# Second staging buffer for the split Q and K parts in the projection stage, with the store waits adjusted to match

A Trainium2 kernel in raw Bass, reviewed for correctness before it was run.

## The reference

~~~python
import numpy as np
import jax
import jax.numpy as jnp
def _softmax(x, axis=-1):
    return jax.nn.softmax(x, axis=axis)
def _gelu(x):
    return jax.nn.gelu(x, approximate=True)
def _silu(x):
    return jax.nn.silu(x)
def _sigmoid(x):
    return jax.nn.sigmoid(x)
def _layernorm(x, axis=-1, eps=1e-05):
    m = jnp.mean(x, axis=axis, keepdims=True)
    v = jnp.var(x, axis=axis, keepdims=True)
    return (x - m) / jnp.sqrt(v + eps)
def _scatter_add(tgt, idx, src, axis=0):
    return tgt.at[idx].add(src)
def _segment_sum(src, seg, n):
    return jax.ops.segment_sum(src, seg, n)
kernel_name = 'mk_macaron_d1_jaxref_r4_0c7779'
def setup_inputs(seed: int=0):
    np.random.seed(seed)
    _w = jnp.asarray
    def _L0_attn_setup():
        import math
        import jax, jax.numpy as jnp
        import numpy as np
        D_MODEL = 256
        N_HEADS = 16
        D_K = D_MODEL // N_HEADS
        D_C = 64
        B, S = (2, 512)
        key = jax.random.key(seed)
        ks = jax.random.split(key, 7)
        sd = lambda fan_in: 1.0 / math.sqrt(fan_in)
        return {'x': jax.random.normal(ks[0], (B, S, D_MODEL), dtype=jnp.float32), 'W_dq': jax.random.uniform(ks[1], (D_MODEL, D_C), minval=-sd(D_MODEL), maxval=sd(D_MODEL), dtype=jnp.float32), 'W_uq': jax.random.uniform(ks[2], (D_C, N_HEADS * D_K), minval=-sd(D_C), maxval=sd(D_C), dtype=jnp.float32), 'W_dkv': jax.random.uniform(ks[3], (D_MODEL, D_C), minval=-sd(D_MODEL), maxval=sd(D_MODEL), dtype=jnp.float32), 'W_uk': jax.random.uniform(ks[4], (D_C, N_HEADS * D_K), minval=-sd(D_C), maxval=sd(D_C), dtype=jnp.float32), 'W_uv': jax.random.uniform(ks[5], (D_C, N_HEADS * D_K), minval=-sd(D_C), maxval=sd(D_C), dtype=jnp.float32), 'W_o': jax.random.uniform(ks[6], (N_HEADS * D_K, D_MODEL), minval=-sd(N_HEADS * D_K), maxval=sd(N_HEADS * D_K), dtype=jnp.float32)}
    _L0_attn_in = _L0_attn_setup()
    def _L0_ffn_setup():
        import jax, jax.numpy as jnp
        import numpy as np
        E = 8
        K = 2
        S = 1
        THRESHOLD = 0.7
        NORM_TOPK = True
        H = 256
        F = 256
        B, SEQ = (2, 256)
        key = jax.random.key(seed)
        k1, k2, k3, k4, k5 = jax.random.split(key, 5)
        hidden_states = jax.random.normal(k1, (B, SEQ, H), jnp.float32)
        gate_weight = jax.random.normal(k2, (E, H), jnp.float32) * 0.02
        gate_up_proj = jax.random.normal(k3, (E, 2 * F, H), jnp.float32) * 0.02
        down_proj = jax.random.normal(k4, (E, H, F), jnp.float32) * 0.02
        sim = jax.random.uniform(k5, (E, E), jnp.float32)
        sim = (sim + sim.T) / 2.0
        sim = sim.at[jnp.arange(E), jnp.arange(E)].set(1.0)
        return {'hidden_states': hidden_states, 'gate_weight': gate_weight, 'gate_up_proj': gate_up_proj, 'down_proj': down_proj, 'similarity_matrix': sim}
    _L0_ffn_in = _L0_ffn_setup()
    _d = {'L0_attn_x': _L0_attn_in['x'], 'L0_attn_W_dq': _L0_attn_in['W_dq'], 'L0_attn_W_uq': _L0_attn_in['W_uq'], 'L0_attn_W_dkv': _L0_attn_in['W_dkv'], 'L0_attn_W_uk': _L0_attn_in['W_uk'], 'L0_attn_W_uv': _L0_attn_in['W_uv'], 'L0_attn_W_o': _L0_attn_in['W_o'], 'L0_ffn_gate_weight': _L0_ffn_in['gate_weight'], 'L0_ffn_gate_up_proj': _L0_ffn_in['gate_up_proj'], 'L0_ffn_down_proj': _L0_ffn_in['down_proj'], 'L0_ffn_similarity_matrix': _L0_ffn_in['similarity_matrix']}
    _x0 = _d['L0_attn_x']
    _d['L0_attn_x'] = jax.random.normal(jax.random.fold_in(jax.random.key(seed), 1), (4, 1024, 256), dtype=_x0.dtype)
    del _x0
    return _d
def reference(L0_attn_x, L0_attn_W_dq, L0_attn_W_uq, L0_attn_W_dkv, L0_attn_W_uk, L0_attn_W_uv, L0_attn_W_o, L0_ffn_gate_weight, L0_ffn_gate_up_proj, L0_ffn_down_proj, L0_ffn_similarity_matrix):
    def _L0_attn_ref(x, W_dq, W_uq, W_dkv, W_uk, W_uv, W_o):
        import math
        import jax, jax.numpy as jnp
        import numpy as np
        D_MODEL = 256
        N_HEADS = 16
        D_K = D_MODEL // N_HEADS
        D_C = 64
        B, S = (2, 512)
        Bx, Sx, _ = x.shape
        c_q = x @ W_dq
        Q = (c_q @ W_uq).reshape(Bx, Sx, N_HEADS, D_K)
        c_kv = x @ W_dkv
        K = (c_kv @ W_uk).reshape(Bx, Sx, N_HEADS, D_K)
        V = (c_kv @ W_uv).reshape(Bx, Sx, N_HEADS, D_K)
        scores = jnp.einsum('bqhd,bkhd->bhqk', Q, K) / math.sqrt(D_K)
        causal = jnp.tril(jnp.ones((Sx, Sx), dtype=bool))
        scores = jnp.where(causal, scores, -jnp.inf)
        attn = jax.nn.softmax(scores, axis=-1)
        out = jnp.einsum('bhqk,bkhd->bqhd', attn, V).reshape(Bx, Sx, N_HEADS * D_K)
        return out @ W_o
    def _L0_ffn_ref(hidden_states, gate_weight, gate_up_proj, down_proj, similarity_matrix):
        import jax, jax.numpy as jnp
        import numpy as np
        E = 8
        K = 2
        S = 1
        THRESHOLD = 0.7
        NORM_TOPK = True
        H = 256
        F = 256
        B, SEQ = (2, 256)
        b, s, h = hidden_states.shape
        x = hidden_states.reshape(-1, h)
        N = x.shape[0]
        logits = x @ gate_weight.T
        probs = jax.nn.softmax(logits.astype(jnp.float32), axis=-1)
        top_w, top_i = jax.lax.top_k(probs, K)
        if NORM_TOPK:
            top_w = top_w / jnp.clip(jnp.sum(top_w, -1, keepdims=True), 1e-12)
        primary_mask = jnp.zeros((E,), bool).at[top_i[:, :S].reshape(-1)].set(True)
        sim = jnp.where(primary_mask[None, :], similarity_matrix.astype(jnp.float32), -jnp.inf)
        best_j = jnp.argmax(sim, axis=-1)
        best_sim = jnp.max(sim, axis=-1)
        ids = jnp.arange(E)
        expert_map = jnp.where(~primary_mask & (best_sim >= THRESHOLD), best_j, ids)
        rerouted = expert_map[top_i]
        rows = jnp.arange(N)[:, None]
        dense = jnp.zeros((N, E), top_w.dtype).at[rows, rerouted].add(top_w)
        fw, fi = jax.lax.top_k(dense, K)
        combine = jnp.zeros((N, E), fw.dtype).at[rows, fi].add(jnp.where(fw > 0, fw, 0.0))
        gu = jnp.einsum('nh,efh->enf', x, gate_up_proj)
        g, u = jnp.split(gu, 2, axis=-1)
        hmid = jax.nn.silu(g) * u
        y = jnp.einsum('enf,ehf->enh', hmid, down_proj)
        out = jnp.einsum('ne,enh->nh', combine, y)
        return out.reshape(b, s, h)
    x = L0_attn_x
    x = x + 0.5 * _L0_ffn_ref(_layernorm(x, axis=-1), L0_ffn_gate_weight, L0_ffn_gate_up_proj, L0_ffn_down_proj, L0_ffn_similarity_matrix)
    x = x + _L0_attn_ref(_layernorm(x, axis=-1), L0_attn_W_dq, L0_attn_W_uq, L0_attn_W_dkv, L0_attn_W_uk, L0_attn_W_uv, L0_attn_W_o)
    x = x + 0.5 * _L0_ffn_ref(_layernorm(x, axis=-1), L0_ffn_gate_weight, L0_ffn_gate_up_proj, L0_ffn_down_proj, L0_ffn_similarity_matrix)
    return x
_drawn_inputs = setup_inputs
def setup_inputs(seed=0):
    import zlib
    import numpy as np
    out = dict(_drawn_inputs(seed))
    spreads = {}
    factors = {'L0_attn_W_dq': 8.0,
     'L0_attn_W_uq': 8.0,
     'L0_attn_W_dkv': 3.416,
     'L0_attn_W_uk': 8.0,
     'L0_attn_W_uv': 3.472,
     'L0_attn_W_o': 3.519,
     'L0_ffn_gate_weight': 5.39,
     'L0_ffn_gate_up_proj': 4.695,
     'L0_ffn_down_proj': 4.695}
    for name, (base, spread) in spreads.items():
        noise = np.random.default_rng([zlib.crc32(name.encode()), seed]).standard_normal(out[name].shape)
        drawn = base * np.exp(spread * noise) if base else spread * noise
        out[name] = jnp.asarray(drawn.astype(out[name].dtype))
    for name, factor in factors.items():
        out[name] = (out[name] * factor).astype(out[name].dtype)
    return out
~~~

## The kernel before

This version passed the check below.

Parts that the change does not touch are left out, as marked.

~~~python
from contextlib import ExitStack
import concourse.bass as bass
from concourse import mybir
F32 = mybir.dt.float32
F32R = mybir.dt.float32r
BF16 = mybir.dt.bfloat16
F16 = mybir.dt.float16
I32 = mybir.dt.int32
ALU = mybir.AluOpType
ACT = mybir.ActivationFunctionType
AX_X = mybir.AxisListType.X
P = 128
B, S, D = 4, 1024, 256
N = B * S
NT = N // P
DC = D // P
E = 8
EP = P // 4
F = 256
EW = 2 * F + D
TOPK = 2
SLOTC = TOPK * NT
U = 4
MT = TOPK * N // P + E
TILES = TOPK * N // P + E - 1
UT = 8
ITS = MT // UT
BITS = (E - 1).bit_length()
GROUPS = 4
GCOLS = SLOTC // GROUPS
H, DK, DL = 16, 16, 64
HG = 4
NG = B * H // HG
QT = S // P
BIG = 3.0e38
NEG = -1.0e30
EPS = 1e-5
THRESHOLD = 0.7
HALF = 0.5
PARTS = 3
Q_PARTS = (0, 0, 0, 1, 1, 2)
K_PARTS = (0, 1, 2, 0, 1, 0)
KROWS = len(Q_PARTS) * DK
MROWS = KROWS + PARTS
VW = 32
OW = DK + 1
SLOTS = 3
RING_BANKS = 3
ST_BANKS = 3
AHEAD = 11
M_BEHIND = 3
READER_LATENCY = 1000
Y_BUFS = 4
Y_LOADED = 16 * TOPK * (NT // U // Y_BUFS)
# ... lines 55 to 64 left out
class Mem:
    def __init__(self, nc, ctx, tag):
        self.nc, self.ctx, self.tag = nc, ctx, tag
    def sb(self, name, shape, dt=F32):
        return self.ctx.enter_context(self.nc.sbuf_tensor(f"{self.tag}_{name}", shape, dt))
    def ps(self, name, shape, dt=F32):
        return self.ctx.enter_context(self.nc.psum_tensor(f"{self.tag}_{name}", shape, dt))
    def sem(self, name):
        return self.ctx.enter_context(self.nc.semaphore(f"{self.tag}_{name}"))
def bc(ap, axis, shape):
    return ap.unsqueeze(axis).to_broadcast(shape)
class Weights:
    def __init__(self, nc, T, M, gate_up, down):
        self.nc, self.T = nc, T
        self.sources = ((slice(0, 2 * F), gate_up), (slice(2 * F, EW), down))
        self.parts = [M.sb(f"w{part}", [P, DC, E, EW], F32R) for part in range(2)]
        self.loaded = [M.sem(f"w_loaded{b}") for b in range(2)]
        self.high_ready, self.low_ready = M.sem("w_high"), M.sem("w_low")
    def whole(self, e):
        return self.parts[1][:, :, bass.ds(e, 1), :].bitcast(F32)
    def load(self, sp, e, b):
        wait(sp, self.loaded[b], (e // 2) * 32)
        for cols, src in self.sources:
            sp.dma_start(self.parts[1][:, :, bass.ds(e, 1), cols].bitcast(F32).rearrange("p c a f -> p (c a) f"),
                         src[bass.ds(e, 1), :, :].rearrange("a (c p) f -> p (a c) f", p=P)).then_inc(self.loaded[b], 16)
    def high(self, act, e, b):
        act.wait_ge(self.loaded[b], (e // 2) * 32 + 32)
        self.nc.scalar.copy(self.parts[0][:, :, bass.ds(e, 1), :], self.whole(e)).then_inc(self.high_ready, 1)
    def low(self, pool, e):
        wait(pool, self.high_ready, e + 1)
        one = bass.ds(e, 1)
        for k in range(DC):
            self.nc.gpsimd.tensor_tensor(self.parts[1][:, k, one, :], self.parts[1][:, k, one, :].bitcast(F32),
                                         self.parts[0][:, k, one, :], ALU.subtract).then_inc(self.low_ready, 1)
def phase_logits(nc, T, tag, x, xn_dram, logits, W, o_dram=None, loads=None, load_others=None):
    with ExitStack() as ctx:
        M = Mem(nc, ctx, tag)
        ln = LayerNorm(nc, T, M)
        CH = NT // U
# ... lines 104 to 116 left out
        BY_DVE = U if attended else U // 2
# ... lines 118 to 135 left out
        def _(sp):
# ... lines 137 to 159 left out
            for b in range(2):
                sp.wait_ge(xn_stored[b], 16 * (CH // 2))
        @block.gpsimd
        def _(pool):
            def step(c, b, has):
                if attended and has(2):
# ... lines 166 to 168 left out
                    for s in range(U):
                        nc.gpsimd.tensor_tensor(att[:, b, s], raw[:, b, s, :, 0:DK], bc(inv[:, b, s, :], 2, [P, H, DK]),
                                                ALU.mult).then_inc(att_ready, 1)
                if has(0):
# ... lines 173 to 276 left out
        def _(act):
            def copy_turned(c, s):
                n = c * U + s
                act.wait_ge(t_done, n + 1)
                wait(act, l_done, c * 2 - 1)
                nc.scalar.copy(xT[:, :, s, :], psT[s % 2][:, 0:D].rearrange("p (k t) -> p k t", k=DC)).then_inc(xT_ready, 1)
            def normalise(c, b):
                act.wait_ge(ln.shift_ready, c + 1)
# ... lines 285 to 289 left out
            def step(c, b, has):
# ... lines 291 to 294 left out
                for s in range(U):
                    if has(-2) and s == 1:
                        act.wait_ge(l_done, c * 2 - 3)
                        nc.scalar.copy(lT[:], psL[0][:, 0:P]).then_inc(l_copied, 1)
                    if attended and has(1):
                        n = (c + 1) * U + s
                        act.wait_ge(at_done, n + 1)
                        wait(act, w_done, n + 1 - U)
                        nc.scalar.copy(aT[:, s], psA[s % 2][:, 0:D].rearrange("p (k t) -> p k t", k=DC)).then_inc(aT_ready, 1)
                    if has(-1):
                        copy_turned(c - 1, s)
                    if has(0) and s == 1 and not attended:
                        normalise(c, b)
                    if has(-2) and s == 3:
                        act.wait_ge(l_done, c * 2 - 2)
                        nc.scalar.copy(logits[:, bass.ds((c - 2) * U, U), :],
                                       psL[1][:, 0:P].rearrange("p (s e) -> p s e", s=U)[:, :, 0:E]).then_inc(l_copied, 1)
                if has(0):
                    if attended:
                        ln.deviation(act, c)
                    W.high(act, c, b)
            steps(step)
def phase_route(nc, T, tag, logits, R, W):
    with ExitStack() as ctx:
        M = Mem(nc, ctx, tag)
# ... lines 320 to 341 left out
        CW = 8
# ... lines 343 to 355 left out
        def _(act):
            act.wait_ge(gap_ready, 1)
            nc.scalar.activation(expgap[:], gap[:], ACT.Exp).then_inc(exp_ready, 1)
            nc.scalar.copy(number16[:], bc(T.iota[:], 2, [P, P, CW])).then_inc(exp_ready, 1)
        @block.vector
        def _(dve):
# ... lines 362 to 366 left out
            for k in range(TOPK):
# ... lines 368 to 374 left out
                if k == 0:
                    c.link(v.scalar_tensor_tensor(rest[:], picked[:, 0], -BIG, logits[:], ALU.mult, ALU.add))
                    src = rest
            v.tensor_tensor(gap[:], top[1][:], top[0][:], ALU.subtract).then_inc(gap_ready, 1)
            dve.wait_ge(counted, 1)
            c.link(v.tensor_reduce(primary[:], ps_count[:, 0:NT * E].rearrange("p (n e) -> p e n", e=E), AX_X, ALU.add))
# ... lines 381 to 391 left out
            c.link(v.scalar_tensor_tensor(moved[:], best[:], THRESHOLD, unmasked[:], ALU.is_ge, ALU.mult))
            c.link(v.tensor_tensor(best_j[:], best_j[:], iota_e, ALU.subtract))
            c.link(v.tensor_tensor(best_j[:], best_j[:], moved[:], ALU.mult))
            c.link(v.tensor_tensor(emap[:], best_j[:], iota_e, ALU.add))
# ... lines 396 to 415 left out
            c.link(v.tensor_tensor_scan(tiles_end[:], ones[:, 0:E], tiles[:], 0.0, ALU.mult, ALU.add))
            c.link(v.tensor_tensor(row0[:], tiles_end[:], tiles[:], ALU.subtract))
            c.link(v.tensor_scalar(row0[:], row0[:], float(P), None, ALU.mult))
            c.link(v.tensor_tensor(big[:], upto[:, 0:SLOTC, :], before, ALU.add))
# ... lines 420 to 476 left out
def phase_experts(nc, T, tag, R, W, xn_dram, y_dram):
    with ExitStack() as ctx:
        M = Mem(nc, ctx, tag)
        RING = 4
        X_AHEAD, H_BEHIND, Y_BEHIND = 3, 2, 4
        STORE_BEHIND = 12
# ... lines 483 to 497 left out
        def chunks(ps):
            return ps[:, 0:D].rearrange("p (c t) -> p c t", c=DC)
        @block.gpsimd
        def _(pool):
            def gather(t):
                wait(pool, xt_done, t + 1 - RING)
                nc.gpsimd.indirect_dma_start(xg[:, t % RING, :], None, xn_dram,
                                             bass.IndirectOffsetOnAxis(ap=R.token[:, t:t + 1], axis=0)).then_inc(x_loaded[t % RING], 16)
            def scatter(t):
                pool.wait_ge(y_ready, t + 1)
                nc.gpsimd.indirect_dma_start(y_dram, bass.IndirectOffsetOnAxis(ap=R.slot[:, t:t + 1], axis=0),
                                             y[:, t % RING, :], None).then_inc(y_stored[t % RING], 16)
            for t in range(TILES + STORE_BEHIND):
# ... lines 511 to 517 left out
        def _(pe):
# ... lines 519 to 532 left out
            def product(out, lhsT, s, e, cols):
                passes = [(a, b, c) for c in range(DC) for a, b in ((0, 0), (0, 1), (1, 0))]
                for n, (a, b, c) in enumerate(passes):
                    ins = nc.tensor.matmul(out, lhsT[a][:, s % RING, c, :], W.parts[b][:, c, bass.ds(e, 1), cols].rearrange("p a f -> p (a f)"),
                                           start=(n == 0), stop=(n == len(passes) - 1))
                return ins
# ... lines 539 to 569 left out
        def _(act):
            def high_x(t):
                s = t
                act.wait_ge(xt_done, t + 1)
                wait(act, gu_done, t + 1 - RING)
                nc.scalar.copy(xT[0][:, s % RING], chunks(psX[s % 2])).then_inc(xhigh_ready, 1)
            def high_h(t):
                s = t
                act.wait_ge(ht_done, t + 1)
                wait(act, y_done, t + 1 - RING)
                nc.scalar.copy(hT[0][:, s % RING], chunks(psH[s % 2])).then_inc(hhigh_ready, 1)
            def copy_y(t):
                s = t
                act.wait_ge(y_done, t + 1)
                wait(act, y_stored[s % RING], 16 * (t // RING))
                nc.scalar.copy(y[:, s % RING, :], psY[s % 2][:, 0:D]).then_inc(y_ready, 1)
            def gated(t):
                s = t
# ... lines 588 to 602 left out
        def _(dve):
            def low_x(t):
                s = t
                dve.wait_ge(xhigh_ready, t + 1)
                nc.vector.tensor_tensor(xT[1][:, s % RING], chunks(psX[s % 2]), xT[0][:, s % RING], ALU.subtract).then_inc(xlow_ready, 1)
            def low_h(t):
                s = t
                dve.wait_ge(hhigh_ready, t + 1)
                nc.vector.tensor_tensor(hT[1][:, s % RING], chunks(psH[s % 2]), hT[0][:, s % RING], ALU.subtract).then_inc(hlow_ready, 1)
            def gated(t):
                s = t
# ... lines 614 to 625 left out
def phase_sum(nc, T, tag, R, x, y_dram, out):
    with ExitStack() as ctx:
        M = Mem(nc, ctx, tag)
        CH = NT // U
# ... lines 630 to 642 left out
        def _(act):
            for c in range(CH):
                rows = slice(c * U, (c + 1) * U)
                act.wait_ge(added, (c + 1) * U)
                act.dma_start(out_view[:, rows, :], x[:, rows, :]).then_inc(stored, 16)
            act.wait_ge(stored, 16 * CH)
        @block.vector
# ... lines 650 to 661 left out
class LayerNorm:
    def __init__(self, nc, T, M):
        self.nc, self.T = nc, T
        self.stats, self.moments = M.sb("stats", [P, U, 6]), M.sb("moments", [P, U, 2])
        self.std, self.rstd, self.shift = M.sb("std", [P, U]), M.sb("rstd", [P, U]), M.sb("shift", [P, U])
        self.stats_done, self.var_ready, self.std_ready = (M.sem(n) for n in ("stats_done", "var_ready", "std_ready"))
    def tile_stats(self, s, rows):
        self.nc.vector.bn_stats(self.stats[:, s:s + 1, :], rows).then_inc(self.stats_done, 1)
    def variance(self, dve, c):
        wait(dve, self.stats_done, c * U + U)
        for s in range(U):
            self.nc.vector.bn_aggr(self.moments[:, s, :], self.stats[:, s, :]).then_inc(self.var_ready, 1)
    def deviation(self, act, c):
        act.wait_ge(self.var_ready, c * U + U)
        self.nc.scalar.activation(self.std[:], self.moments[:, :, 1], ACT.Sqrt, bias=self.T.eps[:]).then_inc(self.std_ready, 1)
    def reciprocal(self, dve, c):
        dve.wait_ge(self.std_ready, c * 2 + 1)
        self.nc.vector.reciprocal(self.rstd[:], self.std[:]).then_inc(self.std_ready, 1)
        dve.wait_ge(self.std_ready, c * 2 + 2)
    def shifts(self, dve):
        self.nc.vector.scalar_tensor_tensor(self.shift[:], self.moments[:, :, 0], -1.0, self.rstd[:],
                                            ALU.mult, ALU.mult).then_inc(self.shift_ready, 1)
    def normalised_by_act(self, s, out, rows):
        return self.nc.scalar.activation(out, rows, ACT.Identity, scale=self.rstd[:, s:s + 1], bias=self.shift[:, s:s + 1])
    def normalised(self, s, out, rows):
        return self.nc.vector.tensor_scalar(out, rows, self.moments[:, s, 0:1], self.rstd[:, s:s + 1], ALU.subtract, ALU.mult)
class Stacks:
    GB = H // HG
    N_LOADS = len(Q_PARTS) + len(K_PARTS)
    def __init__(self, M, qk_dram):
        self.qk_dram = qk_dram
        self.values = M.sb("values", [P, NT, D])
        self.rows_or_prob = M.sb("rows_or_prob", [P, Y_BUFS * TOPK * U * D])
        self.turned_or_values = M.sb("turned_or_values", [P, 2 * U * D + DC * U * P])
        self.parts_or_stacks = M.sb("parts_or_stacks", [P, HG * S])
        self.left_or_out = M.sb("left_or_out", [P, 2 * U * P])
        self.banks = [M.ps(f"bank{i}", [P, 512]) for i in range(8)]
        last = [self.parts_or_stacks[:, i * (HG * S // 2):(i + 1) * (HG * S // 2)].bitcast(BF16).rearrange("p (h t) -> p h t", h=HG)
                for i in range(2)]
        self.qst = [M.sb(f"qst{s}", [P, HG, S], BF16) for s in range(SLOTS - 1)] + [last[0]]
        self.kst = [M.sb(f"kst{s}", [P, HG, S], BF16) for s in range(SLOTS - 1)] + [last[1]]
        self.loaded = [M.sem(f"loaded{s}") for s in range(SLOTS)]
    def load(self, sp, g, slot):
        b, hg = g // self.GB, g % self.GB
        for kind, st, which in ((0, self.qst, Q_PARTS), (1, self.kst, K_PARTS)):
            for r, part in enumerate(which):
                src = self.qk_dram[kind, part, bass.ds(hg * (HG * DK), HG * DK), bass.ds(b * S, S)]
                sp.dma_start(st[slot][r * DK:(r + 1) * DK, :, :],
                             src.rearrange("(h d) t -> d h t", d=DK)).then_inc(self.loaded[slot], 16)
def programs_qkv(nc, ctx, T, tag, R, x, y_dram, A, Q):
    M = Mem(nc, ctx, tag)
    ln = LayerNorm(nc, T, M)
    W = U * P
    CH = N // W
    NU = 4
    WARM = 8
    yk = A.rows_or_prob[:].rearrange("p (b k u d) -> p b k u d", b=Y_BUFS, k=TOPK, u=U)
    xn = A.turned_or_values[:, 0:2 * U * D].rearrange("p (b u d) -> p b u d", b=2, u=U)
    xT = A.turned_or_values[:, 2 * U * D:2 * U * D + DC * W].rearrange("p (k w) -> p k w", k=DC)
    used = NU * PARTS * W // 2
    parts = A.parts_or_stacks[:, 0:used].bitcast(BF16).rearrange("p (u a w) -> p u a w", u=NU, a=PARTS)
    cT = A.parts_or_stacks[:, used:used + 2 * W].rearrange("p (b w) -> p b w", b=2)
    left = A.left_or_out[:].rearrange("p (b w) -> p b w", b=2)
    psK, psT, psC, psU, psV = A.banks[0], A.banks[1:3], A.banks[3], A.banks[4:6], A.banks[6:8]
    parts_stored = [M.sem(f"parts_stored{u}") for u in range(NU)]
    first_added, added, xn_ready, t_done, xT_ready, c_done, cT_ready, u_done, high_ready, left_ready, mid_ready, \
        low_ready, v_done, v_ready = (
            M.sem(n) for n in ("first_added", "added", "xn_ready", "t_done", "xT_ready", "c_done", "cT_ready",
                               "u_done", "high_ready", "left_ready", "mid_ready", "low_ready", "v_done", "v_ready"))
    Q.parts_stored, Q.c_done, Q.left_ready, Q.low_ready, Q.v_done, Q.v_ready = (
        parts_stored, c_done, left_ready, low_ready, v_done, v_ready)
    Q.CH, Q.NU = CH, NU
    y_view = y_dram[0:TOPK * N, :].rearrange("(k n p) d -> p k n d", p=P, k=TOPK)
    qk_dram = A.qk_dram
    def row(c, s):
        return x[:, bass.ds(c * U + s, 1), :].rearrange("p a d -> p (a d)")
    def steps(step):
        for c in range(-2, CH):
            step(c, c % 2, c >= 0, c + 2 < CH)
    def sync(sp):
        def load(c):
            for k in range(TOPK):
                sp.dma_start(yk[:, c % Y_BUFS, k], y_view[:, k, c * U:(c + 1) * U, :]).then_inc(T.y_loaded[c % Y_BUFS], 16)
        def store(c, b):
            if c + Y_BUFS + 1 < CH:
                sp.wait_ge(added, (c + 2) * U)
                load(c + Y_BUFS + 1)
            if c == S // W:
                first_stacks()
            for u in range(NU):
                wait(sp, low_ready, c * NU + u + 1)
                rows = slice((u % 2) * P, (u % 2) * P + P)
                sp.dma_start(qk_dram[u // 2, :, rows, bass.ds(c * W, W)].rearrange("a p t -> p a t"),
                             parts[:, u]).then_inc(parts_stored[u], 16)
        def first_stacks():
            for u in range(NU):
                sp.wait_ge(parts_stored[u], 16 * (S // W))
            A.load(sp, 0, 0)
        for c in range(Y_BUFS + 1):
            if c == Y_BUFS:
                sp.wait_ge(added, U)
            load(c)
        for c in range(CH):
            store(c, c % 2)
        A.load(sp, 1, 1)
        for u in range(NU):
            sp.wait_ge(parts_stored[u], 16 * CH)
    def gpsimd(pool):
        def step(c, b, now, ahead):
            for u in range(NU if now else 0):
                wait(pool, mid_ready, c * NU + u + 1)
                nc.gpsimd.tensor_tensor(parts[:, u, 2, :], left[:, u % 2, :], parts[:, u, 1, :],
                                        ALU.subtract).then_inc(low_ready, 1)
        steps(step)
    def vector(dve):
        def step(c, b, now, ahead):
            a = c + 2
            def stats(s):
                wait(dve, added, a * U + s + 1)
                ln.tile_stats(s, x[:, bass.ds(a * U + s, 1), :])
            for s in range(U):
                if now:
                    r = c * NU + s
                    dve.wait_ge(high_ready, r + 1)
                    wait(dve, low_ready, r - 1)
                    nc.vector.tensor_tensor(left[:, s % 2, :], psU[s % 2][:], parts[:, s, 0, :], ALU.subtract).then_inc(left_ready, 1)
                    Q.early_maxima(dve, c, s)
                if ahead:
                    weight = [R.weight[:, k, bass.ds(a * U + s, 1)] for k in range(TOPK)]
                    if s == 0:
                        dve.wait_ge(T.y_loaded[a % Y_BUFS], (a // Y_BUFS + 1) * 16 * TOPK)
                    nc.vector.scalar_tensor_tensor(row(a, s), yk[:, a % Y_BUFS, 0, s, :], weight[0], row(a, s),
                                                   ALU.mult, ALU.add).then_inc(first_added, 1)
                    if s:
                        stats(s - 1)
                    dve.wait_ge(first_added, a * U + s + 1)
                    nc.vector.scalar_tensor_tensor(row(a, s), yk[:, a % Y_BUFS, 1, s, :], weight[1], row(a, s),
                                                   ALU.mult, ALU.add).then_inc(added, 1)
            if ahead:
                stats(U - 1)
            if ahead:
                ln.variance(dve, a)
                ln.reciprocal(dve, a)
                for s in range(U):
                    if s == 0:
                        wait(dve, t_done, c + 1)
                    ln.normalised(s, xn[:, b, s, :], row(a, s)).then_inc(xn_ready, 1)
        steps(step)
    def tensor(pe):
        def turn(c, b):
            pe.wait_ge(xn_ready, c * U + U)
            wait(pe, xT_ready, c * DC)
            for k in range(DC):
                for s in range(U):
                    ins = nc.tensor.transpose(psT[k][:, s * P:(s + 1) * P], xn[:, b, s, k * P:(k + 1) * P], T.ident[:])
            ins.then_inc(t_done, 1)
        def keep_busy():
            for i in range(WARM):
                nc.tensor.matmul(psK[:], T.ident_bf[:], bc(T.ident_bf[:], 1, [P, U, P]), start=True, stop=True)
        def latents(c, b):
            pe.wait_ge(xT_ready, c * DC + DC)
            wait(pe, cT_ready, c)
            for k in range(DC):
                ins = nc.tensor.matmul(psC[:], T.wdown[:, k, :], xT[:, k, :], start=(k == 0), stop=(k == DC - 1))
            ins.then_inc(c_done, 1)
        def up(c, b, u):
            pe.wait_ge(cT_ready, c + 1)
            wait(pe, left_ready, c * NU + u - 1)
            rows = slice(0, DL) if u < 2 else slice(DL, 2 * DL)
            nc.tensor.matmul(psU[u % 2][:], T.wup[rows, (u % 2) * P:(u % 2 + 1) * P], cT[rows, b, :],
                             start=True, stop=True).then_inc(u_done, 1)
        def values(c, b, i):
            wait(pe, v_ready, c * 2 + i - 1)
            for s in range(2):
                ins = nc.tensor.matmul(psV[i][:, s * D:(s + 1) * D], cT[DL:2 * DL, b, (2 * i + s) * P:(2 * i + s + 1) * P],
                                       T.wuv[DL:2 * DL, :], start=True, stop=True)
            ins.then_inc(v_done, 1)
        def step(c, b, now, ahead):
            more = not isinstance(c, int) or c + 1 < CH
            if not now:
                if c == -1:
                    turn(0, 0)
                    latents(0, 0)
                return
            up(c, b, 0)
            up(c, b, 1)
            values(c, b, 0)
            if more:
                keep_busy()
                turn(c + 1, 1 - b)
            up(c, b, 2)
            up(c, b, 3)
            Q.early_scores(pe, c, 1)
            if more:
                latents(c + 1, 1 - b)
            values(c, b, 1)
            Q.early_scores(pe, c, 3)
        steps(step)
    def scalar(act):
        def copy_turned(c):
            act.wait_ge(t_done, c + 1)
            wait(act, c_done, c)
            for k in range(DC):
                nc.scalar.copy(xT[:, k, :], psT[k][:]).then_inc(xT_ready, 1)
        def copy_latents(c, b):
            act.wait_ge(c_done, c + 1)
            wait(act, v_done, (c - 1) * 2)
            nc.scalar.copy(cT[:, b], psC[:]).then_inc(cT_ready, 1)
        def high(c, u):
            r = c * NU + u
            act.wait_ge(u_done, r + 1)
            wait(act, parts_stored[u], c * 16)
            nc.scalar.copy(parts[:, u, 0, :], psU[u % 2][:]).then_inc(high_ready, 1)
        def middle(c, u):
            act.wait_ge(left_ready, c * NU + u + 1)
            nc.scalar.copy(parts[:, u, 1, :], left[:, u % 2, :]).then_inc(mid_ready, 1)
        def copy_values(c, b, i):
            act.wait_ge(v_done, c * 2 + i + 1)
            nc.scalar.copy(A.values[:, bass.ds(c * U + 2 * i, 2), :], psV[i][:].rearrange("p (s d) -> p s d", s=2)).then_inc(v_ready, 1)
        def step(c, b, now, ahead):
            more = not isinstance(c, int) or c + 1 < CH
            if now:
                high(c, 0)
                high(c, 1)
                middle(c, 0)
                copy_values(c, b, 0)
                if more:
                    copy_turned(c + 1)
                high(c, 2)
                middle(c, 1)
                high(c, 3)
                middle(c, 2)
                if more:
                    copy_latents(c + 1, 1 - b)
                middle(c, 3)
                copy_values(c, b, 1)
            elif c == -1:
                copy_turned(0)
                copy_latents(0, 0)
            if ahead:
                ln.deviation(act, c + 2)
        steps(step)
    return sync, gpsimd, vector, tensor, scalar
def score_units():
    units = []
    for h in range(HG):
        for i in range(QT):
            end = (i + 1) * P
            units.append((h, i, 0, min(end, 512), i))
            if end > 512:
                units.append((h, i, 512, end - 512, i + QT // 2))
    return units
def plan_step(units, later, with_before):
    width = lambda j, c: min((c + 1) * 512, S) - max(c * 512, j * P)
    ring = [("s", u, 1) for u in range(AHEAD, len(units))] if later else []
    after = [("s", u, 2) for u in range(AHEAD)] if later > 1 else []
    if later:
        ring += after[:M_BEHIND] + [("m", 1)] + after[M_BEHIND:]
    if with_before:
        at = 4 if later else 0
        ring[at:at] = [("o", c) for c in range(2)]
    st = [("st", j, c, h) for j in range(QT) for c in range(2) for h in range(HG) if width(j, c) > 0]
    pv = [("pv", j, c) for j in range(QT) for c in range(2) if width(j, c) > 0]
    need_s = sum(units[x[1]][3] for x in ring if x[0] == "s") or 1
    need_t = sum(width(x[1], x[2]) for x in st)
    order, ring_free, st_free = [], [0.0] * RING_BANKS, [0.0] * ST_BANKS
    exp_end, pv_end = {}, {}
    t = dve = act = had_s = had_t = joined = 0.0
    n_ring = n_st = n_pv = 0
    while n_ring < len(ring) or n_st < len(st) or n_pv < len(pv):
        can = []
        if n_ring < len(ring):
            can.append((max(t, ring_free[n_ring % RING_BANKS], joined if ring[n_ring][0] == "m" else 0.0), had_s / need_s, "r"))
        if n_st < len(st):
            _, j, c, h = st[n_st]
            slot_free = pv_end.get((j - 2, c), 0.0 if j < 2 else float("inf"))
            can.append((max(t, st_free[n_st % ST_BANKS], slot_free - 300), had_t / need_t, "t"))
        if n_pv < len(pv):
            _, j, c = pv[n_pv]
            ready = max(exp_end.get((j, c, h), float("inf")) for h in range(HG))
            can.append((max(t, ready), 0.0, "p"))
        start, _, what = min(can)
        if what == "r":
            kind, u = ring[n_ring][:2]
            w = units[u][3] if kind == "s" else 512
            t = start + w / 2.4
            dve = max(dve, t + READER_LATENCY) + 64 + (w if kind == "s" else 900) * 1.04
            ring_free[n_ring % RING_BANKS] = dve + 60
            if (kind, u, ring[n_ring][-1]) == ("s", len(units) - 1, 1):
                dve += 400
                joined = dve + 100
            had_s += units[u][3] if kind == "s" else 0
# ... lines 954 to 972 left out
def programs_attention(nc, ctx, T, tag, A, o_dram, Q):
    M = Mem(nc, ctx, tag)
    units = score_units()
    NS = len(units)
    QHALF = QT // 2
    MROW = HG * QT
    n_pv = {(j, c): n for n, (j, c) in enumerate((j, c) for j in range(QT) for c in range(2) if j < QHALF * (c + 1))}
    n_st = {(j, c, h): n * HG + h for (j, c), n in n_pv.items() for h in range(HG)}
    PV, ST = len(n_pv), len(n_st)
# ... lines 982 to 987 left out
    neg, mid = M.sb("neg", [MROW, P]), M.sb("mid", [MROW, P])
    mparts = M.sb("mparts", [MROW, PARTS, P], BF16)
    oT = A.left_or_out[:].rearrange("p (c t) -> p c t", c=2)
    orow = M.sb("orow", [P, 2, 512 // VW, OW])
# ... lines 992 to 997 left out
    RING = NS + 3
    POOL0 = 3 * SLOTS
    CHAIN = 4
# ... lines 1001 to 1018 left out
    def sync(sp):
# ... lines 1020 to 1026 left out
        def load_max(g, slot):
            wait(sp, m_ready, g + 1)
            for part in range(PARTS):
                sp.dma_start(qst[slot][KROWS + part:KROWS + part + 1, :, :], mparts[:, part, :]).then_inc(m_loaded, 16)
        def step(g, k, later, with_before):
# ... lines 1032 to 1043 left out
        for c in range(2):
            sp.wait_ge(o_stored[c], 16 * NG)
    def heads(rows, width):
        return rows[:].rearrange("p j (h w) -> p (j h) w", w=width)
    def gpsimd(pool):
        first = Chain(pool, pool_done)
        pool.wait_ge(Q.c_done, Q.CH)
        for s in range(SLOTS):
            first.link(nc.gpsimd.memset(vst[s][:], 0.0))
            first.link(nc.gpsimd.memset(heads(vst[s], VW)[:, :, DK:DK + 1], 1.0))
        pool.wait_ge(Q.v_done, 2 * Q.CH)
        pool.wait_ge(Q.v_ready, 2 * Q.CH)
        for u in range(Q.NU):
            pool.wait_ge(Q.parts_stored[u], 16 * Q.CH)
        for s in range(SLOTS):
            first.link(nc.gpsimd.memset(kst[s][KROWS:MROWS, :, :], 1.0))
        def step(g, k, later, with_before):
            wait(pool, loaded[k], ((g - k) // SLOTS) * (16 * N_LOADS) + 16 * N_LOADS)
            wait(pool, pool_done, g + POOL0)
            b, hg = g // A.GB, g % A.GB
            rows = A.values[:, bass.ds(b * QT, QT), bass.ds(hg * (HG * DK), HG * DK)]
            nc.gpsimd.tensor_copy(vst[k][:].rearrange("p j (h w) -> p j h w", w=VW)[:, :, :, 0:DK],
                                  rows.rearrange("p j (h w) -> p j h w", w=DK)).then_inc(pool_done, 1)
        steps(step)(pool)
    def score(pe, u, slot, r, bank):
# ... lines 1069 to 1077 left out
    def tensor(pe):
# ... lines 1079 to 1109 left out
        def step(g, k, later, with_before):
            base, idx, asked = ring_base(g), 0, False
            pe.wait_ge(m_loaded, g * (16 * PARTS) + 16 * PARTS)
            for what, *at in plans[later, with_before][0]:
                if what == "st":
# ... lines 1115 to 1138 left out
        pe.wait_ge(pool_done, POOL0)
        pe.wait_ge(Q.left_ready, Q.CH * Q.NU)
        pe.wait_ge(Q.v_ready, 2 * Q.CH)
        steps(step)(pe)
        for c in range(2):
            turn_out(NG - 1, c, out_at(NG - 1, c) - 1, ring_bank(NG - 1, 2 + c))
    def scalar(act):
        def copy_out(g, c):
            act.wait_ge(pv_done, g * PV + n_pv[QHALF * (c + 1) - 1, c] + 1)
            nc.scalar.copy(oT[:, c, :], psO[c][:]).then_inc(o_copied, 1)
        def step(g, k, later, with_before):
            for (j, c), n in n_pv.items():
# ... lines 1151 to 1161 left out
            copy_out(g, 1)
        act.wait_ge(Q.low_ready, Q.CH * Q.NU)
        steps(step)(act)
    def row_max(dve, u, r, bank):
# ... lines 1166 to 1177 left out
    def vector(dve):
# ... lines 1179 to 1186 left out
        def split_max(g, r, bank):
            dve.wait_ge(filled, r + 1)
            wait(dve, m_loaded, g * (16 * PARTS))
            nc.vector.tensor_scalar(neg[:], psR[bank][0:MROW, 0:P], -1.0, None, ALU.mult).then_inc(drained, 1)
            dve.wait_ge(drained, r + 1)
            link(nc.vector.tensor_copy(mparts[:, 0], neg[:]), g, 2)
            link(nc.vector.tensor_tensor(mid[:], neg[:], mparts[:, 0], ALU.subtract), g, 3)
            link(nc.vector.tensor_copy(mparts[:, 1], mid[:]), g, 4)
            nc.vector.tensor_tensor(mparts[:, 2], mid[:], mparts[:, 1], ALU.subtract).then_inc(m_ready, 1)
        def copy_rows(g, c, r, bank):
            dve.wait_ge(filled, r + 1)
# ... lines 1198 to 1218 left out
        for c in range(2):
            copy_rows(NG - 1, c, out_at(NG - 1, c) - 1, ring_bank(NG - 1, 2 + c))
    return sync, gpsimd, vector, tensor, scalar
class Handover:
    EARLY = {(6, 3): 6, (7, 1): 6, (7, 3): 6}
    def early(self, c, s):
        return sum(n for at, n in self.EARLY.items() if at < (c, s))
def phase_middle(nc, T, R, x, y_dram, A, o_dram):
    with ExitStack() as ctx:
        Q = Handover()
# ... lines 1229 to 1232 left out
        def _(sp):
            first[0](sp)
            then[0](sp)
        @block.gpsimd
        def _(pool):
            first[1](pool)
# ... lines 1239 to 1253 left out
def phase_constants(nc, T, M):
# ... lines 1255 to 1269 left out
    def make(pool):
        g = nc.gpsimd
        g.memset(T.gateT[:], 0.0).then_inc(T.gate_clear, 1)
        c = Chain(pool, made)
# ... lines 1274 to 1314 left out
def program(nc, x, W_dq, W_uq, W_dkv, W_uk, W_uv, W_o, gate, gate_up, down, similarity, out):
    with ExitStack() as ctx:
        M = Mem(nc, ctx, "all")
        T = Tables()
        xs = M.sb("x", [P, NT, D])
        logits = M.sb("logits", [P, NT, E])
        R = Routing(M, 0)
# ... lines 1322 to 1328 left out
        xn_dram = nc.dram_tensor("xn_rows", (N, D), F32).ap()
        y_dram = nc.dram_tensor("y_rows", (TOPK * N + MT * P, D), F32).ap()
        qk_dram = nc.dram_tensor("qk_parts", (2, PARTS, D, N), BF16).ap()
        o_dram = nc.dram_tensor("o_rows", (N, H * OW), F32).ap()
# ... lines 1333 to 1353 left out
        def moe(tag, o_rows, *loads):
            with ExitStack() as layer:
                W = Weights(nc, T, Mem(nc, layer, tag), gate_up, down)
# ... lines 1357 to 1360 left out
        with ExitStack() as both:
            A = Stacks(Mem(nc, both, "stacks"), qk_dram)
# ... lines 1363 to 1365 left out
def kernel(L0_attn_x, L0_attn_W_dq, L0_attn_W_uq, L0_attn_W_dkv, L0_attn_W_uk, L0_attn_W_uv, L0_attn_W_o, L0_ffn_gate_weight,
# ... lines 1367 to 1369 left out
    from concourse.bass_utils import run_bass_kernel_spmd
    rows = np.ascontiguousarray
    arrays = {
        "x": rows(L0_attn_x).reshape(N, D),
        "w_dq": rows(L0_attn_W_dq), "w_uq": rows(L0_attn_W_uq), "w_dkv": rows(L0_attn_W_dkv),
        "w_uk": rows(L0_attn_W_uk), "w_uv": rows(L0_attn_W_uv), "w_o": rows(L0_attn_W_o),
        "gate": rows(np.transpose(L0_ffn_gate_weight)),
        "gate_up": rows(np.transpose(L0_ffn_gate_up_proj, (0, 2, 1))),
        "down": rows(np.transpose(L0_ffn_down_proj, (0, 2, 1))),
        "similarity": rows(L0_ffn_similarity_matrix).reshape(E * E),
    }
    nc = bacc.Bacc("TRN2", target_bir_lowering=False, num_devices=1)
    args = [nc.dram_tensor(f"in_{k}", a.shape, mybir.dt.from_np(a.dtype), kind="ExternalInput").ap() for k, a in arrays.items()]
    out = nc.dram_tensor("out_rows", (N, D), F32, kind="ExternalOutput").ap()
# ... lines 1384 to 1387 left out
~~~

## The change

The Q/K projection splits each up-projected tile into three bf16 parts in SBUF and stores them to `qk_dram`. The change gives this staging area two buffers, chosen by the parity of the chunk: the old area in `parts_or_stacks` and a new tile `M.sb("parts", [P, used])`. ScalarE then waits only for the store of two chunks ago before it writes a buffer again. The store of one chunk can therefore overlap the computation of the next.

~~~diff
--- before.py
+++ after.py
@@ -718,9 +718,10 @@
     yk = A.rows_or_prob[:].rearrange("p (b k u d) -> p b k u d", b=Y_BUFS, k=TOPK, u=U)
     xn = A.turned_or_values[:, 0:2 * U * D].rearrange("p (b u d) -> p b u d", b=2, u=U)
     xT = A.turned_or_values[:, 2 * U * D:2 * U * D + DC * W].rearrange("p (k w) -> p k w", k=DC)
     used = NU * PARTS * W // 2
-    parts = A.parts_or_stacks[:, 0:used].bitcast(BF16).rearrange("p (u a w) -> p u a w", u=NU, a=PARTS)
+    parts = [rows.bitcast(BF16).rearrange("p (u a w) -> p u a w", u=NU, a=PARTS)
+             for rows in (A.parts_or_stacks[:, 0:used], M.sb("parts", [P, used])[:])]
     cT = A.parts_or_stacks[:, used:used + 2 * W].rearrange("p (b w) -> p b w", b=2)
     left = A.left_or_out[:].rearrange("p (b w) -> p b w", b=2)
     psK, psT, psC, psU, psV = A.banks[0], A.banks[1:3], A.banks[3], A.banks[4:6], A.banks[6:8]
     parts_stored = [M.sem(f"parts_stored{u}") for u in range(NU)]
@@ -751,9 +752,9 @@
             for u in range(NU):
                 wait(sp, low_ready, c * NU + u + 1)
                 rows = slice((u % 2) * P, (u % 2) * P + P)
                 sp.dma_start(qk_dram[u // 2, :, rows, bass.ds(c * W, W)].rearrange("a p t -> p a t"),
-                             parts[:, u]).then_inc(parts_stored[u], 16)
+                             parts[b][:, u]).then_inc(parts_stored[u], 16)
         def first_stacks():
             for u in range(NU):
                 sp.wait_ge(parts_stored[u], 16 * (S // W))
             A.load(sp, 0, 0)
@@ -769,9 +770,9 @@
     def gpsimd(pool):
         def step(c, b, now, ahead):
             for u in range(NU if now else 0):
                 wait(pool, mid_ready, c * NU + u + 1)
-                nc.gpsimd.tensor_tensor(parts[:, u, 2, :], left[:, u % 2, :], parts[:, u, 1, :],
+                nc.gpsimd.tensor_tensor(parts[b][:, u, 2, :], left[:, u % 2, :], parts[b][:, u, 1, :],
                                         ALU.subtract).then_inc(low_ready, 1)
         steps(step)
     def vector(dve):
         def step(c, b, now, ahead):
@@ -783,9 +784,9 @@
                 if now:
                     r = c * NU + s
                     dve.wait_ge(high_ready, r + 1)
                     wait(dve, low_ready, r - 1)
-                    nc.vector.tensor_tensor(left[:, s % 2, :], psU[s % 2][:], parts[:, s, 0, :], ALU.subtract).then_inc(left_ready, 1)
+                    nc.vector.tensor_tensor(left[:, s % 2, :], psU[s % 2][:], parts[b][:, s, 0, :], ALU.subtract).then_inc(left_ready, 1)
                     Q.early_maxima(dve, c, s)
                 if ahead:
                     weight = [R.weight[:, k, bass.ds(a * U + s, 1)] for k in range(TOPK)]
                     if s == 0:
@@ -866,35 +867,35 @@
         def copy_latents(c, b):
             act.wait_ge(c_done, c + 1)
             wait(act, v_done, (c - 1) * 2)
             nc.scalar.copy(cT[:, b], psC[:]).then_inc(cT_ready, 1)
-        def high(c, u):
+        def high(c, b, u):
             r = c * NU + u
             act.wait_ge(u_done, r + 1)
-            wait(act, parts_stored[u], c * 16)
-            nc.scalar.copy(parts[:, u, 0, :], psU[u % 2][:]).then_inc(high_ready, 1)
-        def middle(c, u):
+            wait(act, parts_stored[u], (c - 1) * 16)
+            nc.scalar.copy(parts[b][:, u, 0, :], psU[u % 2][:]).then_inc(high_ready, 1)
+        def middle(c, b, u):
             act.wait_ge(left_ready, c * NU + u + 1)
-            nc.scalar.copy(parts[:, u, 1, :], left[:, u % 2, :]).then_inc(mid_ready, 1)
+            nc.scalar.copy(parts[b][:, u, 1, :], left[:, u % 2, :]).then_inc(mid_ready, 1)
         def copy_values(c, b, i):
             act.wait_ge(v_done, c * 2 + i + 1)
             nc.scalar.copy(A.values[:, bass.ds(c * U + 2 * i, 2), :], psV[i][:].rearrange("p (s d) -> p s d", s=2)).then_inc(v_ready, 1)
         def step(c, b, now, ahead):
             more = not isinstance(c, int) or c + 1 < CH
             if now:
-                high(c, 0)
-                high(c, 1)
-                middle(c, 0)
+                high(c, b, 0)
+                high(c, b, 1)
+                middle(c, b, 0)
                 copy_values(c, b, 0)
                 if more:
                     copy_turned(c + 1)
-                high(c, 2)
-                middle(c, 1)
-                high(c, 3)
-                middle(c, 2)
+                high(c, b, 2)
+                middle(c, b, 1)
+                high(c, b, 3)
+                middle(c, b, 2)
                 if more:
                     copy_latents(c + 1, 1 - b)
-                middle(c, 3)
+                middle(c, b, 3)
                 copy_values(c, b, 1)
             elif c == -1:
                 copy_turned(0)
                 copy_latents(0, 0)
~~~

## The check

The check is the build for the chip, then a run in the instruction-level simulator with its race detector on. The run must end, and the outputs must be finite and agree with the reference within bounds. The ways it can end:

A. it passes
B. a data race: two accesses to the same memory (SBUF, PSUM or DRAM) that nothing orders, a PSUM bank conflict among them
C. a semaphore race: a wait that different increments can meet, or an increment or clear that is not ordered with a wait and can change what the wait sees
D. deadlock or hang: instructions wait on each other for ever, whether the build finds the cycle, the simulator stops, or the run times out
E. NaN or inf turns up in an output or on the way
F. wrong values: finite, but they differ from the reference by more than the check allows
G. a read of memory that was never written or still holds another tile's data, or an access out of bounds
H. the build refuses the kernel: no space, an operand or instruction that the hardware rules do not allow, or a check of the builder such as low-precision accumulation
I. the chip stops the program with an error

## The review, before the run

**Indices and aliasing.** `steps` is a Python loop, so `b = c % 2` is a plain int. Store, `low`, `left`, `high` and `middle` all take `parts[b]` of their own chunk. Both list entries have the same shape, and `cT` still starts at `used`. Of the two entries, only `parts[0]` shares bytes with the last `qst`/`kst` slot. The Pool memset of `kst` still waits for `16 * Q.CH` on each `parts_stored[u]`. Safe.

**Space.** `used` is 4·3·512/2 = 3072 fp32, or 12 KiB per partition. `Stacks` takes 32+32+12+16+4+32 = 128 KiB and `xs` takes 32 KiB. Logits, tables, routing and attention scratch are perhaps 20 KiB. That gives about 192 KiB of roughly 208 KiB usable, so it probably fits; the tables are not shown.

**Compute chain inside a chunk.** `left` is reused after `wait(dve, low_ready, r - 1)`. `psU` is reused after `left_ready`. `mid_ready` and `low_ready` are each incremented by one in-order engine. None of these changed. Attention has its own waits on `low_ready`, `left_ready`, `v_ready` and `c_done`, so it does not rely on the removed throttle. No wait was raised, so there is no new deadlock. At c = 0 the target is -16, and the `wait` helper already receives such values, as in `(c - 1) * 2`.

**`parts_stored[u]`: the least trusted place.** There are still only four semaphores, one per `u`, while each `u` now has two buffers.

In the old code `high(c, u)` waited for `c * 16`. Store c needs `low_ready` of chunk c, which needs `high(c, u)`. Store c-1 was therefore complete before store c could be issued, and at most one DMA per semaphore was in flight.

In the new code the wait is `wait(act, parts_stored[u], (c - 1) * 16)`. Take c = 2, u = 0, target 16:
- Store 0 is issued after `low_ready >= 1`.
- Store 1 is issued after `low_ready >= 5`. That needs `high(1, 0)`, whose own target is 0, so it does not wait for store 0.
- On SP, `store(1)` waits only for `added` and `low_ready`. Nothing there waits for `parts_stored`.
- Both DMAs can thus be in flight on `parts_stored[0]` when ScalarE reaches `high(2, 0)`.

The Trainium skill's page on DMA bandwidth and descriptors says a DMA's 16 increments come from engines that finish independently. It adds that DMAs of one queue do not complete in order, so a shared semaphore can reach a threshold from a mix of two transfers. Sixteen may be 10 from store 0 and 6 from store 1. ScalarE would then overwrite `parts[0][:, 0, 0, :]` while store 0 still reads it.

At c = 3 the target is 32. `first_stacks` makes SP see 32 before it issues store 2, so that trip is clean. From c = 4 to 7 the ambiguity returns: at c = 4 the target is 48, and stores 2 and 3 are unordered.

A store of 128·3·512·2 bytes, about 393 KB, probably finishes well before the same `u` of the next chunk. The values in the run should therefore be right. A detector that follows ordering rather than elapsed time still sees two unordered increments able to meet one wait.

The rest of the kernel avoids this pattern. `x_loaded[t % RING]`, `y_stored[t % RING]` and `T.y_loaded[c % Y_BUFS]` are one per slot. `Weights.load` makes SP wait for `(e // 2) * 32` before reusing `loaded[b]`, although each expert has its own destination. That wait serves only the semaphore. The totals `16 * (S // W)` and `16 * CH` remain sound, because every issued store counts toward them.

**Numerics.** Arithmetic and dtypes are unchanged, and each part is written before it is read.

Chances: A 9%, B 7%, C 78%, D 1%, E 0%, F 1%, G 1%, H 3%, I 0%.

Forecast: C

## The result

The version failed with a semaphore race.

~~~text
SemaphoreRace: Activation (I-15327) waits for semaphore $166 q_parts_stored0 >= 16, which can be met by SP (I-7303) (incremented it to 16) and also by SP (I-7314) (incremented it to 32): on hardware the wait may pass after either.
~~~

## The repair

A later version passed the same check. Against the failing version:

~~~diff
--- before.py
+++ after.py
@@ -718,19 +718,19 @@
     yk = A.rows_or_prob[:].rearrange("p (b k u d) -> p b k u d", b=Y_BUFS, k=TOPK, u=U)
     xn = A.turned_or_values[:, 0:2 * U * D].rearrange("p (b u d) -> p b u d", b=2, u=U)
     xT = A.turned_or_values[:, 2 * U * D:2 * U * D + DC * W].rearrange("p (k w) -> p k w", k=DC)
     used = NU * PARTS * W // 2
     parts = [rows.bitcast(BF16).rearrange("p (u a w) -> p u a w", u=NU, a=PARTS)
              for rows in (A.parts_or_stacks[:, 0:used], M.sb("parts", [P, used])[:])]
     cT = A.parts_or_stacks[:, used:used + 2 * W].rearrange("p (b w) -> p b w", b=2)
     left = A.left_or_out[:].rearrange("p (b w) -> p b w", b=2)
     psK, psT, psC, psU, psV = A.banks[0], A.banks[1:3], A.banks[3], A.banks[4:6], A.banks[6:8]
-    parts_stored = [M.sem(f"parts_stored{u}") for u in range(NU)]
+    parts_stored = [M.sem(f"parts_stored{b}") for b in range(2)]
     first_added, added, xn_ready, t_done, xT_ready, c_done, cT_ready, u_done, high_ready, left_ready, mid_ready, \
         low_ready, v_done, v_ready = (
             M.sem(n) for n in ("first_added", "added", "xn_ready", "t_done", "xT_ready", "c_done", "cT_ready",
                                "u_done", "high_ready", "left_ready", "mid_ready", "low_ready", "v_done", "v_ready"))
     Q.parts_stored, Q.c_done, Q.left_ready, Q.low_ready, Q.v_done, Q.v_ready = (
         parts_stored, c_done, left_ready, low_ready, v_done, v_ready)
     Q.CH, Q.NU = CH, NU
     y_view = y_dram[0:TOPK * N, :].rearrange("(k n p) d -> p k n d", p=P, k=TOPK)
     qk_dram = A.qk_dram
@@ -741,38 +741,37 @@
             step(c, c % 2, c >= 0, c + 2 < CH)
     def sync(sp):
         def load(c):
             for k in range(TOPK):
                 sp.dma_start(yk[:, c % Y_BUFS, k], y_view[:, k, c * U:(c + 1) * U, :]).then_inc(T.y_loaded[c % Y_BUFS], 16)
         def store(c, b):
             if c + Y_BUFS + 1 < CH:
                 sp.wait_ge(added, (c + 2) * U)
                 load(c + Y_BUFS + 1)
-            if c == S // W:
-                first_stacks()
+            if c in (S // W, S // W + 2):
+                stacks((c - S // W) // 2)
             for u in range(NU):
                 wait(sp, low_ready, c * NU + u + 1)
                 rows = slice((u % 2) * P, (u % 2) * P + P)
                 sp.dma_start(qk_dram[u // 2, :, rows, bass.ds(c * W, W)].rearrange("a p t -> p a t"),
-                             parts[b][:, u]).then_inc(parts_stored[u], 16)
-        def first_stacks():
-            for u in range(NU):
-                sp.wait_ge(parts_stored[u], 16 * (S // W))
-            A.load(sp, 0, 0)
+                             parts[b][:, u]).then_inc(parts_stored[b], 16)
+        def stacks(g):
+            for stored in parts_stored:
+                sp.wait_ge(stored, (g + S // W // 2) * (16 * NU))
+            A.load(sp, g, g)
         for c in range(Y_BUFS + 1):
             if c == Y_BUFS:
                 sp.wait_ge(added, U)
             load(c)
         for c in range(CH):
             store(c, c % 2)
-        A.load(sp, 1, 1)
-        for u in range(NU):
-            sp.wait_ge(parts_stored[u], 16 * CH)
+        for stored in parts_stored:
+            sp.wait_ge(stored, (CH // 2) * (16 * NU))
     def gpsimd(pool):
         def step(c, b, now, ahead):
             for u in range(NU if now else 0):
                 wait(pool, mid_ready, c * NU + u + 1)
                 nc.gpsimd.tensor_tensor(parts[b][:, u, 2, :], left[:, u % 2, :], parts[b][:, u, 1, :],
                                         ALU.subtract).then_inc(low_ready, 1)
         steps(step)
     def vector(dve):
         def step(c, b, now, ahead):
@@ -865,19 +864,19 @@
             for k in range(DC):
                 nc.scalar.copy(xT[:, k, :], psT[k][:]).then_inc(xT_ready, 1)
         def copy_latents(c, b):
             act.wait_ge(c_done, c + 1)
             wait(act, v_done, (c - 1) * 2)
             nc.scalar.copy(cT[:, b], psC[:]).then_inc(cT_ready, 1)
         def high(c, b, u):
             r = c * NU + u
             act.wait_ge(u_done, r + 1)
-            wait(act, parts_stored[u], (c - 1) * 16)
+            wait(act, parts_stored[b], (c // 2) * (16 * NU))
             nc.scalar.copy(parts[b][:, u, 0, :], psU[u % 2][:]).then_inc(high_ready, 1)
         def middle(c, b, u):
             act.wait_ge(left_ready, c * NU + u + 1)
             nc.scalar.copy(parts[b][:, u, 1, :], left[:, u % 2, :]).then_inc(mid_ready, 1)
         def copy_values(c, b, i):
             act.wait_ge(v_done, c * 2 + i + 1)
             nc.scalar.copy(A.values[:, bass.ds(c * U + 2 * i, 2), :], psV[i][:].rearrange("p (s d) -> p s d", s=2)).then_inc(v_ready, 1)
         def step(c, b, now, ahead):
             more = not isinstance(c, int) or c + 1 < CH
@@ -1048,20 +1047,20 @@
         return rows[:].rearrange("p j (h w) -> p (j h) w", w=width)
     def gpsimd(pool):
         first = Chain(pool, pool_done)
         pool.wait_ge(Q.c_done, Q.CH)
         for s in range(SLOTS):
             first.link(nc.gpsimd.memset(vst[s][:], 0.0))
             first.link(nc.gpsimd.memset(heads(vst[s], VW)[:, :, DK:DK + 1], 1.0))
         pool.wait_ge(Q.v_done, 2 * Q.CH)
         pool.wait_ge(Q.v_ready, 2 * Q.CH)
-        for u in range(Q.NU):
-            pool.wait_ge(Q.parts_stored[u], 16 * Q.CH)
+        for stored in Q.parts_stored:
+            pool.wait_ge(stored, (Q.CH // 2) * (16 * Q.NU))
         for s in range(SLOTS):
             first.link(nc.gpsimd.memset(kst[s][KROWS:MROWS, :, :], 1.0))
         def step(g, k, later, with_before):
             wait(pool, loaded[k], ((g - k) // SLOTS) * (16 * N_LOADS) + 16 * N_LOADS)
             wait(pool, pool_done, g + POOL0)
             b, hg = g // A.GB, g % A.GB
             rows = A.values[:, bass.ds(b * QT, QT), bass.ds(hg * (HG * DK), HG * DK)]
             nc.gpsimd.tensor_copy(vst[k][:].rearrange("p j (h w) -> p j h w", w=VW)[:, :, :, 0:DK],
                                   rows.rearrange("p j (h w) -> p j h w", w=DK)).then_inc(pool_done, 1)
~~~

## Which parts matter

Each of these was run through the same check:

- only the part of the repair at lines 727 to 727 (from `parts_stored = [M.sem(f"parts_stored{u}") for u in range(NU)]`) of the failing version: was refused by the build ("IndexError: list index out of range /   line 1233, in phase_middle: @block.sync /   line 1235, in _: first[0](sp)")
- only the part of the repair at lines 874 to 874 (from `wait(act, parts_stored[u], (c - 1) * 16)`) of the failing version: deadlocked ("DeadlockException: Deadlock detected! / simulate(): machine quiescent with 22 timeline(s) still parked — deadlock: /   core 0 I-10209: parked on DeviceAcquire { device: Engine { engine: PE, component: WAIT_STAGE }, role: OTHER, parts: DeviceParts { mask: 65535, mode: 0 } }")
- the repair without its part at lines 727 to 727 (from `parts_stored = [M.sem(f"parts_stored{u}") for u in range(NU)]`) of the failing version: deadlocked ("DeadlockException: Deadlock detected! / simulate(): machine quiescent with 22 timeline(s) still parked — deadlock: /   core 0 I-10293: parked on DeviceAcquire { device: Engine { engine: PE, component: WAIT_STAGE }, role: OTHER, parts: DeviceParts { mask: 65535, mode: 0 } }")
- the repair without its part at lines 767 to 769 (from `A.load(sp, 1, 1)`) of the failing version: was refused by the build ("IndexError: list index out of range /   line 1364, in program: phase_middle(nc, T, R, xs, y_dram, A, o_dram) /   line 1233, in phase_middle: @block.sync")
- the repair without its part at lines 874 to 874 (from `wait(act, parts_stored[u], (c - 1) * 16)`) of the failing version: was refused by the build ("IndexError: list index out of range /   line 903, in scalar: steps(step) /   line 741, in steps: step(c, c % 2, c >= 0, c + 2 < CH)")
- the repair without its part at lines 1057 to 1058 (from `for u in range(Q.NU):`) of the failing version: was refused by the build ("IndexError: list index out of range /   line 1363, in program: phase_middle(nc, T, R, xs, y_dram, A, o_dram) /   line 1236, in phase_middle: @block.gpsimd")

## Why

**The fault.** The change gave `parts` two buffers but kept one semaphore per `u`: `parts_stored = [M.sem(f"parts_stored{u}") for u in range(NU)]`. It also lowered the ScalarE wait to `wait(act, parts_stored[u], (c - 1) * 16)`. Stores of both buffers for one `u` now increment the same semaphore and can be in flight together.

**Counting to the message.** `parts_stored[0]` receives one increment of 16 per chunk. The increment to 16 is therefore the first store with u = 0 (chunk 0), and the increment to 32 is the second (chunk 1). A ScalarE wait for 16 on this semaphore occurs only at c = 2, u = 0, so that is the reported wait.

Chunk 1's store needs `low_ready >= 5`. That needs `high(1, 1, 0)`, whose store target is 0. SP waits for no store before issuing it. Nothing orders the two stores, so the tool holds that either can meet the wait, and on a chip 16 can be made up from a mix of both. `high(2, 0, 0)` may then overwrite `parts[0]` while chunk 0's store still reads it.

Before the change the target was `c * 16`. The store of chunk c could not be issued until the store of chunk c-1 had landed, so each semaphore had at most one DMA in flight.

**The repair.** It makes the semaphores follow the buffers: `parts_stored{b}` for two values of `b`, incremented by `.then_inc(parts_stored[b], 16)`. ScalarE waits for `(c // 2) * (16 * NU)`.
- At c = 2 the target is 64, the sum of all four stores of chunk 0.
- The next increment of that semaphore is chunk 2's first store. It needs `low_ready >= 9`, hence `high(2, 0, 0)`, which comes after the wait.
- At that wait the target is thus everything issued so far on that semaphore; the chunk's later waits repeat a target that ScalarE has already seen. Several stores share it, but the wait asks for all of them.

This cures the ordering rather than silencing the check. The final waits follow: CH is 8, so each semaphore ends at 4 × 64 = 256.

**Runs of parts.** Neither of the two single parts that were run works alone.
- Only line 727: the old `[u]` indexing runs past two semaphores, an IndexError.
- Leaving out 767–769, 874 or 1057–1058 gives the same error.
- Only line 874: ScalarE's `high(2, 0, 0)` stands before `middle(2, 0, 0)`. Pool's `low` and then SP's chunk 2 store follow from that `middle`. ScalarE waits for 64 on `parts_stored[0]`, but chunks 0 and 1 give only 32. The next increment is that store, so the chain is a cycle.
- Leaving out line 727: four semaphores remain, but only indices 0 and 1 are incremented. In SP's code `stacks(0)` stands before the chunk 2 stores and waits for 64 on index 2, which no instruction increments.

In both deadlocks the tool names a parked PE timeline. The origins given here come from counting, not from its text.

**Unrelated or unsettled.** The repair also moves `A.load(sp, 1, 1)` from the end to c = 4, as `stacks(1)`. Group 1 belongs to batch 0, which chunks 0 and 1 complete. ScalarE already waits for the stores of chunks 2 and 3 before chunks 4 and 5 reuse their buffers. The move therefore looks like scheduling and not part of the cure. No run separates it: omitting 767–769 failed on the index in the loop beside it.

One semaphore per (`b`, `u`) with target `(c // 2) * 16` should also cure the fault; not run. Whether the failing version's values would have been right is not shown.

## On a chip

It could do harm: the Trainium skill's page on DMA bandwidth and descriptors says the up to 16 engines of a DMA finish independently, and that with two DMAs in flight on one semaphore a wait can pass before the first has landed. ScalarE could then overwrite `parts[0]` under a store, and wrong Q or K parts could reach `qk_dram` without an error. It needs one DMA engine to be still on the older store of a `u` when others have finished the newer one, and no chip run is shown, so how often it would happen is unknown.

## The review in hindsight

The review was right, and it named the very wait that the tool reported: "Take c = 2, u = 0, target 16". The deciding step was noticing "still only four semaphores, one per `u`, while each `u` now has two buffers". It then checked that store 1 depends on `high(1, 0)`, whose target does not cover store 0, and that SP's waits in `store(1)` are on `added` and `low_ready`. Comparing with the old target `c * 16` showed what the change had removed.

Its guess that the new tile fits is borne out, since the repaired version keeps that tile and passed. Its remark that the values "should therefore be right" is an estimate of timing that no run confirms. The forecast of a semaphore race rests on the ordering, not on this estimate.

## What to carry to other kernels

When a buffer is doubled, count how many DMAs can be in flight on one completion semaphore once the reuse wait is loosened by a trip: if a wait can then be met by a mix of two buffers' DMAs, double or re-key the semaphores, or make the issuer wait for the earlier DMA first, as `Weights.load` does. For a wait on a shared DMA semaphore, check that its target is the sum of every increment that can have been issued by then, leaving out those whose issuer is ordered after the wait or after the counted increments; a target that covers only the older of two unordered DMAs can be met by a mix of both. Re-keying touches every increment, wait and total at once: in the runs above, applying or omitting single parts gave an index error or a deadlock.
